# SiLU gate of the expert FFN rebuilt on Tanh with the half folded into the routing rows, two vector ops fewer per slice in the loop and one handshake fewer per slice, and the last query copy reordered

A Trainium2 kernel in raw Bass, reviewed for correctness before it was run.

## The reference

~~~python
import numpy as np
import jax
import jax.numpy as jnp
def _softmax(x, axis=-1):
    return jax.nn.softmax(x, axis=axis)
def _gelu(x):
    return jax.nn.gelu(x, approximate=True)
def _silu(x):
    return jax.nn.silu(x)
def _sigmoid(x):
    return jax.nn.sigmoid(x)
def _layernorm(x, axis=-1, eps=1e-05):
    m = jnp.mean(x, axis=axis, keepdims=True)
    v = jnp.var(x, axis=axis, keepdims=True)
    return (x - m) / jnp.sqrt(v + eps)
def _scatter_add(tgt, idx, src, axis=0):
    return tgt.at[idx].add(src)
def _segment_sum(src, seg, n):
    return jax.ops.segment_sum(src, seg, n)
kernel_name = 'mk_seq_postln_d1_jaxref_r8_0263f9'
def setup_inputs(seed: int=0):
    np.random.seed(seed)
    _w = jnp.asarray
    def _L0_attn_setup():
        import jax, jax.numpy as jnp
        import numpy as np
        HIDDEN = 128
        HEADS = 16
        BATCH = 2
        SEQ = 256
        key = jax.random.key(seed)
        k1, k2, k3 = jax.random.split(key, 3)
        x = jax.random.normal(k1, (BATCH, SEQ, HIDDEN), dtype=jnp.float32)
        w_qkv = jax.random.normal(k2, (3 * HIDDEN, HIDDEN), dtype=jnp.float32)
        w_o = jax.random.normal(k3, (HIDDEN, HIDDEN), dtype=jnp.float32)
        return {'x': x, 'w_qkv': w_qkv, 'w_o': w_o}
    _L0_attn_in = _L0_attn_setup()
    def _L0_ffn_setup():
        import jax, jax.numpy as jnp
        import numpy as np
        D_MODEL, D_FF, N_EXPERTS, TOP_K = (128, 256, 8, 2)
        B, S = (2, 256)
        key = jax.random.key(seed)
        ks = jax.random.split(key, 6)
        sd = 1.0 / np.sqrt(D_MODEL)
        sf = 1.0 / np.sqrt(D_FF)
        return {'x': jax.random.normal(ks[0], (B, S, D_MODEL), jnp.float32), 'router_w': jax.random.normal(ks[1], (N_EXPERTS, D_MODEL), jnp.float32) * sd, 'gate_w': jax.random.normal(ks[2], (N_EXPERTS, D_MODEL, D_FF), jnp.float32) * sd, 'gate_b': jnp.zeros((N_EXPERTS, D_FF), jnp.float32), 'up_w': jax.random.normal(ks[3], (N_EXPERTS, D_MODEL, D_FF), jnp.float32) * sd, 'up_b': jnp.zeros((N_EXPERTS, D_FF), jnp.float32), 'down_w': jax.random.normal(ks[4], (N_EXPERTS, D_FF, D_MODEL), jnp.float32) * sf, 'down_b': jnp.zeros((N_EXPERTS, D_MODEL), jnp.float32)}
    _L0_ffn_in = _L0_ffn_setup()
    _d = {'L0_attn_x': _L0_attn_in['x'], 'L0_attn_w_qkv': _L0_attn_in['w_qkv'], 'L0_attn_w_o': _L0_attn_in['w_o'], 'L0_ffn_router_w': _L0_ffn_in['router_w'], 'L0_ffn_gate_w': _L0_ffn_in['gate_w'], 'L0_ffn_gate_b': _L0_ffn_in['gate_b'], 'L0_ffn_up_w': _L0_ffn_in['up_w'], 'L0_ffn_up_b': _L0_ffn_in['up_b'], 'L0_ffn_down_w': _L0_ffn_in['down_w'], 'L0_ffn_down_b': _L0_ffn_in['down_b']}
    _x0 = _d['L0_attn_x']
    _d['L0_attn_x'] = jax.random.normal(jax.random.fold_in(jax.random.key(seed), 1), (1, 2048, 128), dtype=_x0.dtype)
    del _x0
    return _d
def reference(L0_attn_x, L0_attn_w_qkv, L0_attn_w_o, L0_ffn_router_w, L0_ffn_gate_w, L0_ffn_gate_b, L0_ffn_up_w, L0_ffn_up_b, L0_ffn_down_w, L0_ffn_down_b):
    def _L0_attn_ref(x, w_qkv, w_o):
        import jax, jax.numpy as jnp
        import numpy as np
        HIDDEN = 128
        HEADS = 16
        BATCH = 2
        SEQ = 256
        b, s, hid = x.shape
        heads = HEADS
        d = hid // heads
        qkv = x @ w_qkv.T * hid ** (-0.5)
        qkv = qkv.reshape(b, s, 3, heads, d)
        q = jnp.transpose(qkv[:, :, 0], (0, 2, 1, 3))
        k = jnp.transpose(qkv[:, :, 1], (0, 2, 1, 3))
        v = jnp.transpose(qkv[:, :, 2], (0, 2, 1, 3))
        scores = jnp.einsum('bhqd,bhkd->bhqk', q, k) * d ** (-0.5)
        attn = jax.nn.softmax(scores, axis=-1) * (s / np.sqrt(s - 1.0))
        out = jnp.einsum('bhqk,bhkd->bhqd', attn, v) * s ** (-0.5)
        out = jnp.transpose(out, (0, 2, 1, 3)).reshape(b, s, hid)
        return out @ w_o.T * hid ** (-0.5)
    def _L0_ffn_ref(x, router_w, gate_w, gate_b, up_w, up_b, down_w, down_b):
        import jax, jax.numpy as jnp
        import numpy as np
        D_MODEL, D_FF, N_EXPERTS, TOP_K = (128, 256, 8, 2)
        B, S = (2, 256)
        b, s, d = x.shape
        xf = x.reshape(b * s, d)
        n = xf.shape[0]
        router_logits = xf @ router_w.T
        probs = jax.nn.softmax(router_logits, axis=-1)
        topv, topi = jax.lax.top_k(probs, TOP_K)
        mask = jnp.zeros_like(probs).at[jnp.arange(n)[:, None], topi].set(1.0)
        probs = probs * mask
        probs = probs / (probs.sum(axis=-1, keepdims=True) + 1e-09)
        g = jnp.einsum('nd,edf->nef', xf, gate_w) + gate_b
        u = jnp.einsum('nd,edf->nef', xf, up_w) + up_b
        h = jax.nn.silu(g) * u
        expert_out = jnp.einsum('nef,efd->ned', h, down_w) + down_b
        y = jnp.einsum('ne,ned->nd', probs, expert_out)
        return y.reshape(b, s, d)
    x = L0_attn_x
    x = _layernorm(x + _L0_attn_ref(x, L0_attn_w_qkv, L0_attn_w_o), axis=-1)
    x = _layernorm(x + _L0_ffn_ref(x, L0_ffn_router_w, L0_ffn_gate_w, L0_ffn_gate_b, L0_ffn_up_w, L0_ffn_up_b, L0_ffn_down_w, L0_ffn_down_b), axis=-1)
    return x
_drawn_inputs = setup_inputs
def setup_inputs(seed=0):
    import zlib
    import numpy as np
    out = dict(_drawn_inputs(seed))
    spreads = {'L0_ffn_gate_b': (0.0, 0.1), 'L0_ffn_up_b': (0.0, 0.1), 'L0_ffn_down_b': (0.0, 0.1)}
    factors = {}
    for name, (base, spread) in spreads.items():
        noise = np.random.default_rng([zlib.crc32(name.encode()), seed]).standard_normal(out[name].shape)
        drawn = base * np.exp(spread * noise) if base else spread * noise
        out[name] = jnp.asarray(drawn.astype(out[name].dtype))
    for name, factor in factors.items():
        out[name] = (out[name] * factor).astype(out[name].dtype)
    return out
~~~

## The kernel before

This version passed the check below.

Parts that the change does not touch are left out, as marked.

~~~python
from contextlib import ExitStack
import concourse.bass as bass
from concourse import mybir
F32 = mybir.dt.float32
BF16 = mybir.dt.bfloat16
I32 = mybir.dt.int32
ALU = mybir.AluOpType
ACT = mybir.ActivationFunctionType
AX_X = mybir.AxisListType.X
P = 128
TOKENS = 2048
HID = 128
HEADS = 16
D = HID // HEADS
CHUNK = 512
CHUNKS = TOKENS // CHUNK
TILES = CHUNK // P
KEY_TILES = TOKENS // P
PAIRS = HEADS // 2
GROUPS = HEADS // 4
EXPERTS, D_FF = 8, 256
SLICES = EXPERTS * D_FF // P
SLOT_Q = (0, 0, 0, 1, 1, 1, 2)
SLOT_K = (0, 1, 2, 0, 1, 2, 0)
SLOTS = len(SLOT_Q)
SHIFT_ROW = SLOTS * D
ROWS = SHIFT_ROW + 3
HALF = 64
VW = D + 1
V_COLS = HEADS * VW + 32 - VW + 1
SCORE_SCALE = float(HID) ** -1.0 * float(D) ** -0.5
OUT_SCALE = (float(HID) ** -0.5) ** 2 * (TOKENS / (TOKENS - 1.0) ** 0.5) * float(TOKENS) ** -0.5
RAISE = 14464.0
REACH = 100.0 / SCORE_SCALE
LN_EPS = 1e-5
UNITS = GROUPS * KEY_TILES
HALVES = 2 * UNITS
ATTN_JOBS = GROUPS - 1
J_LAST_GROUP, J_ATTN_T, J_PROJ, J_X1T, J_ROUTER, J_PROBS_T, J_SLICE0 = range(7)
J_Y = J_SLICE0 + SLICES
FFN_JOBS = J_Y + 1
JOB_AT = {0: J_LAST_GROUP, 1: J_ATTN_T, 2: J_PROJ, 5: J_X1T, 6: J_ROUTER, 9: J_PROBS_T}
SLICE_AT = (12, 16, 18, 21, 24, 27, 32, 34, 37, 40, 43, 48, 50, 53, 56, 59)
LAST_DOWN_AT, Y_AT = 62, 63
ATTN_STEPS = 3
FFN_STEPS = 105
LOADS = SLOTS * 16
class Chain:
    def __init__(self, engine, sem, base):
        self.engine, self.sem, self.base, self.n = engine, sem, base, 0
    def link(self, instruction):
        instruction.then_inc(self.sem, 1)
        self.n += 1
        self.engine.wait_ge(self.sem, self.base + self.n)
def build_layer(nc, x, xT, wqkvT, woT, routerT, gate_w, gate_b, up_w, up_b, down_w, down_b,
                identity, head_of, rank, out, force_true_max=False):
    reach = -1.0 if force_true_max else REACH
    with ExitStack() as ctx:
        def sb(name, shape, dt=F32):
            return ctx.enter_context(nc.sbuf_tensor(name, shape, dt))
        def sem(name):
            return ctx.enter_context(nc.semaphore(name))
        xT_sb = sb("xT_sb", [P, TOKENS])
        wqkv_sb = sb("wqkv_sb", [P, 3 * HID])
        wo_sb = sb("wo_sb", [P, HID])
        router_sb = sb("router_sb", [P, EXPERTS])
        ident = sb("ident", [P, P])
        head_sum = sb("head_sum", [P, HEADS])
        head_sum_b = sb("head_sum_b", [P, HEADS], BF16)
        rank_sb = sb("rank_sb", [P, TILES, EXPERTS])
        gate_bias = sb("gate_bias", [P, SLICES])
        neg_gate_bias = sb("neg_gate_bias", [P, SLICES])
        up_bias = sb("up_bias", [P, SLICES])
        down_bias = sb("down_bias", [EXPERTS, HID])
        keys = sb("keys", [P, PAIRS, TOKENS], BF16)
        q_next = sb("q_next", [P, PAIRS, CHUNK], BF16)
        q_now = sb("q_now", [P, PAIRS, CHUNK], BF16)
        values = sb("values", [P, KEY_TILES, V_COLS])
        probs = sb("probs", [P, 2, 2, 2 * CHUNK])
        ones = sb("ones", [96, CHUNK], BF16)
        weights = sb("weights", [P, 3 * SLICES * P])
        gate_sb = weights[:, 0:SLICES * P]
        up_sb = weights[:, SLICES * P:2 * SLICES * P]
        down_sb = weights[:, 2 * SLICES * P:3 * SLICES * P].rearrange("p (s d) -> p s d", s=SLICES)
        shift = weights[0:HEADS, 0:TOKENS]
        shift_parts = weights[0:HEADS, TOKENS:TOKENS + 3 * TOKENS // 2].bitcast(BF16) \
            .rearrange("h (s n) -> h s n", s=3)
        shared = sb("shared", [P, 16 * CHUNK])
        parts = shared[:, 0:12 * CHUNK].bitcast(BF16).rearrange("p (i s n) -> p i s n", i=2 * CHUNKS, s=3)
        shift_rest = shared[0:HEADS, 0:TOKENS]
        route_rows = shared[:, 0:8 * CHUNK].rearrange("p (e n) -> p e n", e=EXPERTS)
        exp_gate = shared[:, 8 * CHUNK:10 * CHUNK].rearrange("p (i n) -> p i n", i=2)
        weighted = shared[:, 10 * CHUNK:12 * CHUNK].rearrange("p (i n) -> p i n", i=2)
        sigmoid = shared[:, 12 * CHUNK:13 * CHUNK]
        silu = shared[:, 13 * CHUNK:14 * CHUNK]
        hidden = shared[:, 14 * CHUNK:16 * CHUNK].rearrange("p (i n) -> p i n", i=2)
        squares = sb("squares", [P, 2, CHUNK], BF16)
        rest = sb("rest", [P, 2, CHUNK])
        norm_max = sb("norm_max", [HEADS, 2 * CHUNKS])
        key_sum = sb("key_sum", [P, CHUNKS])
        key_mean = sb("key_mean", [P, 1])
        key_mean2 = sb("key_mean2", [P, 1])
        kq_max = sb("kq_max", [HEADS, 3])
        lengths = sb("lengths", [HEADS, 3])
        key_reach = sb("key_reach", [HEADS, 1])
# ... lines 106 to 108 left out
        tile_max = sb("tile_max", [P, 2, 32])
        heads_raw = sb("heads_raw", [P, GROUPS, CHUNK])
        inv_sum = sb("inv_sum", [P, TILES, 4])
        attn = sb("attn", [P, TILES, HID])
# ... lines 113 to 117 left out
        var_eps = sb("var_eps", [P, TILES])
        minus_half = sb("minus_half", [P, TILES])
        eps = sb("eps", [P, TILES])
        rstd = sb("rstd", [P, TILES])
        x1 = sb("x1", [P, TILES, HID])
        x1T = sb("x1T", [P, CHUNK])
        small = sb("small", [P, 8, TILES])
        route = sb("route", [P, 8, TILES, EXPERTS])
        routeT = sb("routeT", [EXPERTS, CHUNK])
        yT = sb("yT", [P, CHUNK])
        result = sb("result", [P, TILES, HID])
        banks = ctx.enter_context(nc.psum_tensor("banks", [P, 8, CHUNK], F32))
        ACC, W0, W1, Y = 4, 5, 6, 7
        kq_dram = nc.dram_tensor("kq_parts", [2, 3, HID, TOKENS], BF16, kind="Internal").ap()
        shift_dram = nc.dram_tensor("shift_parts", [3, HEADS, TOKENS], BF16, kind="Internal").ap()
        route_dram = nc.dram_tensor("route_rows", [EXPERTS, CHUNK], F32, kind="Internal").ap()
        wqkv_loaded, consts_loaded = sem("wqkv_loaded"), sem("consts_loaded")
        xT_loaded = [sem(f"xT_loaded{c}") for c in range(CHUNKS)]
        weights_loaded = sem("weights_loaded")
        projected, squared = sem("projected"), sem("squared")
        parts_ready, norms_filled, norms_taken, norms_kept = sem("parts_ready"), sem("norms_filled"), sem("norms_taken"), sem("norms_kept")
        head_sum_ready, key_max_ready, bound_ready = sem("head_sum_ready"), sem("key_max_ready"), sem("bound_ready")
        mean_ready, mean_filled, lengths_ready = sem("mean_ready"), sem("mean_filled"), sem("lengths_ready")
        parts_stored = sem("parts_stored")
        keys_loaded = [sem("keys_loaded0"), sem("keys_loaded1")]
        slots_loaded = [sem("slots_loaded0"), sem("slots_loaded1")]
        shift_loaded = [sem("shift_loaded0"), sem("shift_loaded1")]
        values_cleared, v_filled, values_ready = sem("values_cleared"), sem("v_filled"), sem("values_ready")
        ones_ready, flag_ready, shift_ready, shift_stored = sem("ones_ready"), sem("flag_ready"), sem("shift_ready"), sem("shift_stored")
        q_cleared, shift_zeroed, tile_max_cleared = sem("q_cleared"), sem("shift_zeroed"), sem("tile_max_cleared")
        setup_step = sem("setup_step")
        max_filled, max_taken, max_chunk_used, max_q_loaded, max_chunk_loaded, max_step = sem("max_filled"), sem("max_taken"), sem("max_chunk_used"), sem("max_q_loaded"), sem("max_chunk_loaded"), sem("max_step")
        scores_ready, exp_done, pv_done, acc_taken = sem("scores_ready"), sem("exp_done"), sem("pv_done"), sem("acc_taken")
        q_ready, attn_filled, attn_freed, attn_step = sem("q_ready"), sem("attn_filled"), sem("attn_freed"), sem("attn_step")
        ffn_filled, ffn_freed, ffn_step = sem("ffn_filled"), sem("ffn_freed"), sem("ffn_step")
        x_loaded, stats_taken, var_ready, eps_added, rstd_ready, x1_ready = sem("x_loaded"), sem("stats_taken"), sem("var_ready"), sem("eps_added"), sem("rstd_ready"), sem("x1_ready")
        logits_ready, router_exp, route_ready, route_stored, route_loaded = sem("logits_ready"), sem("router_exp"), sem("route_ready"), sem("route_stored"), sem("route_loaded")
        gate_exp, h_ready, down_done, y_filled, y_taken = sem("gate_exp"), sem("h_ready"), sem("down_done"), sem("y_filled"), sem("y_taken")
        result_ready, result_stored = sem("result_ready"), sem("result_stored")
        def load_slots(engine, chunk0, half, done):
            for j, part in enumerate(SLOT_Q):
                src = kq_dram[1, part, half * HALF:(half + 1) * HALF, bass.ds(chunk0, CHUNK)]
                engine.dma_start(q_next[half * HALF + j * D:half * HALF + (j + 1) * D, :, :],
                                 src.rearrange("(g d) n -> d g n", d=D)).then_inc(done, 16)
        def load_shift(engine, chunk0, half):
            row = half * HALF + SHIFT_ROW
            engine.dma_start(q_next[row:row + 3, :, :],
# ... lines 165 to 175 left out
        KEYS_LOADED = (2 * SLOTS + 1) * 16
        PARTS_STORED = 2 * CHUNKS * 16
        block = ctx.enter_context(nc.Block())
        @block.sync
        def _(sp):
# ... lines 181 to 184 left out
            for dst, src in ((head_sum[:], head_of), (ident[:], identity), (wo_sb[:], woT),
                             (router_sb[:], routerT), (rank_sb[:], rank), (gate_bias[:], gate_b),
                             (up_bias[:], up_b), (down_bias[:], down_b)):
                sp.dma_start(dst, src).then_inc(consts_loaded, 16)
# ... lines 189 to 203 left out
            with sp.If(true_max != 0):
                sp.wait_ge(slots_loaded[0], LOADS)
                sp.wait_ge(slots_loaded[1], LOADS)
                sp.sem_inc(max_chunk_loaded, 1)
                for n, c in enumerate((1, 2, 3, 0)):
                    sp.wait_ge(max_chunk_used, n + 1)
                    load_slots(sp, c * CHUNK, 0, max_q_loaded)
                    load_slots(sp, c * CHUNK, 1, max_q_loaded)
                    sp.wait_ge(max_q_loaded, (n + 1) * 2 * LOADS)
                    sp.sem_inc(max_chunk_loaded, 1)
                sp.wait_ge(max_q_loaded, 4 * 2 * LOADS)
            sp.wait_ge(shift_ready, 1)
            sp.dma_start(shift_dram.rearrange("s h n -> h s n"), shift_parts).then_inc(shift_stored, 16)
            sp.wait_ge(shift_stored, 16)
            load_shift(sp, 0, 0)
            sp.dma_start(gate_sb.rearrange("p (e f) -> p e f", e=EXPERTS), gate_w.rearrange("e p f -> p e f")) \
                .then_inc(weights_loaded, 16)
            sp.dma_start(up_sb.rearrange("p (e f) -> p e f", e=EXPERTS), up_w.rearrange("e p f -> p e f")) \
                .then_inc(weights_loaded, 16)
            sp.dma_start(down_sb, down_w.rearrange("e (s p) d -> p (e s) d", p=P)).then_inc(weights_loaded, 16)
            def next_queries(c, chunk):
                sp.wait_ge(q_ready, GROUPS * (c + 1))
                load_slots(sp, chunk * CHUNK, 0, slots_loaded[0])
                load_shift(sp, chunk * CHUNK, 0)
            def route_and_result(f):
                sp.wait_ge(route_ready, f + 1)
                sp.dma_start(route_dram, routeT[:]).then_inc(route_stored, 16)
                sp.wait_ge(route_stored, 16 * (f + 1))
                sp.dma_start(route_rows, route_dram.partition_broadcast(P)).then_inc(route_loaded, 16)
                sp.wait_ge(result_ready, f + 1)
                sp.dma_start(out[bass.ds(f * CHUNK, CHUNK), :].rearrange("(t p) c -> p t c", p=P),
                             result[:]).then_inc(result_stored, 16)
            def next_x(f):
                sp.wait_ge(stats_taken, 2 * f - 1)
                sp.dma_start(x_res[:], x[bass.ds(f * CHUNK, CHUNK), :].rearrange("(t p) c -> p t c", p=P)) \
                    .then_inc(x_loaded, 16)
# ... lines 240 to 247 left out
        def _(pool):
# ... lines 249 to 269 left out
            def next_queries(c, chunk):
                pool.wait_ge(q_ready, GROUPS * (c + 1))
                load_slots(pool, chunk * CHUNK, 1, slots_loaded[1])
                load_shift(pool, chunk * CHUNK, 1)
            def norms(f):
                for n in range(2):
                    pool.wait_ge(var_ready, 2 * f + n + 1)
                    nc.gpsimd.tensor_tensor(var_eps[:], mean_var[:, :, 1], eps[:], ALU.add).then_inc(eps_added, 1)
                    pool.wait_ge(eps_added, 2 * f + n + 1)
                    nc.gpsimd.tensor_tensor(rstd[:], var_eps[:], minus_half[:], ALU.pow).then_inc(rstd_ready, 1)
            next_queries(0, 1)
            with pool.Fori(1, CHUNKS) as c:
                next_queries(c, (c + 1) % CHUNKS)
                norms(c - 1)
            norms(CHUNKS - 1)
        @block.scalar
        def _(act):
            act.wait_ge(consts_loaded, 16 * 8)
            nc.scalar.mul(neg_gate_bias[:], gate_bias[:], -1.0)
            nc.scalar.copy(head_sum_b[:], head_sum[:]).then_inc(head_sum_ready, 1)
            def keep_norms(i):
                act.wait_ge(norms_taken, i + 1)
                nc.scalar.copy(shift[:, (i - CHUNKS) * CHUNK:(i - CHUNKS + 1) * CHUNK], banks[0:HEADS, W0 + i % 2, :]) \
                    .then_inc(norms_kept, 1)
            for i in range(2 * CHUNKS):
                act.wait_ge(projected, i + 1)
                nc.scalar.activation(parts[:, i, 0, :], banks[:, i % 4, :], ACT.Copy,
                                     accum_out=key_sum[:, i:i + 1] if i < CHUNKS else None)
                if i >= 2:
                    act.wait_ge(norms_filled, i - 1)
# ... lines 300 to 305 left out
            nc.scalar.activation(lengths[:], kq_max[:], ACT.Sqrt).then_inc(lengths_ready, 1)
            nc.scalar.activation(shift, shift, ACT.Sqrt, scale=kq_max[:, 0:1]).then_inc(bound_ready, 1)
            act.wait_ge(values_cleared, 2)
            for b in range(4):
# ... lines 310 to 313 left out
            def exp_half(c, j):
# ... lines 315 to 319 left out
                nc.scalar.activation(probs[:, u % 2, j % 2, :], banks[:, pair:pair + 2, :].rearrange("p b n -> p (b n)"),
                                     ACT.Exp, scale=SCORE_SCALE).then_inc(exp_done, 1)
            def router_exp_step(f):
                act.wait_ge(logits_ready, f + 1)
                nc.scalar.activation(route[:, 1], route[:, 0], ACT.Exp).then_inc(router_exp, 1)
            def gate_step(f, s, tail):
                act.wait_ge(ffn_filled, FFN_JOBS * f + (J_SLICE0 + s + 1))
                if s >= 2:
                    act.wait_ge(ffn_freed, FFN_JOBS * (f + 1) + (J_SLICE0 + s - 1))
                bank = (W0, 0, 2)[s % 3] if tail else W0
                if tail:
                    nc.scalar.activation(exp_gate[:, s % 2, :], banks[:, bank, :], ACT.Silu,
                                         bias=gate_bias[:, s:s + 1]).then_inc(gate_exp, 1)
                else:
                    nc.scalar.activation(exp_gate[:, s % 2, :], banks[:, bank, :], ACT.Exp,
                                         bias=neg_gate_bias[:, s:s + 1], scale=-1.0).then_inc(gate_exp, 1)
            def attention(c, with_ffn):
                for u in range(UNITS):
                    exp_half(c, 2 * u)
                    exp_half(c, 2 * u + 1)
                    if with_ffn:
                        if JOB_AT.get(u) == J_ROUTER:
                            router_exp_step(c - 1)
                        if u in SLICE_AT:
                            gate_step(c - 1, SLICE_AT.index(u), False)
# ... lines 345 to 347 left out
            router_exp_step(CHUNKS - 1)
            for s in range(SLICES):
                gate_step(CHUNKS - 1, s, True)
        @block.vector
        def _(dve):
            chain = Chain(dve, setup_step, 0)
            def max_norms(i):
                dve.wait_ge(norms_filled, i + 1)
                nc.vector.tensor_reduce(norm_max[:, i:i + 1], banks[0:HEADS, W0 + i % 2, :], AX_X, ALU.max) \
                    .then_inc(norms_taken, 1)
            for i in range(2 * CHUNKS):
                dve.wait_ge(squared, i + 1)
                chain.link(nc.vector.tensor_tensor(rest[:, i % 2, :], banks[:, i % 4, :], parts[:, i, 0, :], ALU.subtract))
                chain.link(nc.vector.tensor_copy(parts[:, i, 1, :], rest[:, i % 2, :]))
                nc.vector.tensor_tensor(parts[:, i, 2, :], rest[:, i % 2, :], parts[:, i, 1, :], ALU.subtract) \
                    .then_inc(parts_ready, 1)
                if i >= 1:
                    max_norms(i - 1)
                if i == CHUNKS:
                    chain.link(nc.vector.tensor_reduce(key_mean[:], key_sum[:], AX_X, ALU.add))
                    nc.vector.scalar_tensor_tensor(out=key_mean2[:], in0=key_mean[:], scalar=1.0 / TOKENS ** 2,
                                                   in1=key_mean[:], op0=ALU.mult, op1=ALU.mult).then_inc(mean_ready, 1)
            max_norms(2 * CHUNKS - 1)
            dve.wait_ge(norms_taken, 2 * CHUNKS)
# ... lines 372 to 413 left out
            with dve.Else():
                nc.vector.tensor_scalar(shift_parts[:, 0, :], shift, RAISE, -1.0, ALU.max, ALU.mult) \
                    .then_inc(shift_ready, 1)
            def copy_queries(group):
                pairs = slice(2 * group, 2 * group + 2)
                nc.vector.tensor_copy(q_now[:, pairs, :], q_next[:, pairs, :]).then_inc(q_ready, 1)
# ... lines 420 to 428 left out
            for group in range(GROUPS):
                copy_queries(group)
            def normalise(group, freed, chain):
                raw = banks[:, W0, :].rearrange("p (t h v) -> p t h v", t=TILES, v=32)
                chain.link(nc.vector.reciprocal(inv_sum[:].unsqueeze(3), raw[:, :, :, D:VW]))
# ... lines 434 to 439 left out
                ins.then_inc(freed, 1)
            def layernorm(f, which, dst, chain, ready):
                for t in range(TILES):
                    ins = nc.vector.bn_stats(stats[:, t, :], before_ln[:, t, :])
                chain.link(ins)
                dve.sem_inc(stats_taken, 1)
                for t in range(TILES):
                    ins = nc.vector.bn_aggr(mean_var[:, t, :], stats[:, t, :])
# ... lines 448 to 450 left out
                for t in range(TILES):
                    ins = nc.vector.tensor_scalar(dst[:, t, :], before_ln[:, t, :], mean_var[:, t, 0:1], rstd[:, t:t + 1],
                                                  ALU.subtract, ALU.mult)
                ins.then_inc(ready, 1)
            def ffn_job(f, job, chain, tail):
                dve.wait_ge(ffn_filled, FFN_JOBS * f + (job + 1))
                w0, w1 = banks[:, W0, :], banks[:, W1, :]
                if job == J_LAST_GROUP:
                    normalise(GROUPS - 1, ffn_freed, chain)
                elif job == J_ATTN_T:
                    nc.vector.tensor_copy(attnT[:], w1).then_inc(ffn_freed, 1)
                elif job == J_PROJ:
                    dve.wait_ge(x_loaded, 16 * (f + 1))
                    ins = nc.vector.scalar_tensor_tensor(
                        out=before_ln[:].rearrange("p t c -> p (t c)"), in0=w0, scalar=OUT_SCALE,
                        in1=x_res[:].rearrange("p t c -> p (t c)"), op0=ALU.mult, op1=ALU.add)
                    ins.then_inc(ffn_freed, 1)
                    dve.wait_ge(ffn_freed, FFN_JOBS * (f + 1) + (job + 1))
                    layernorm(f, 0, x1, chain, x1_ready)
                elif job == J_X1T:
                    nc.vector.tensor_copy(x1T[:], w1).then_inc(ffn_freed, 1)
                elif job == J_ROUTER:
                    router(f, chain)
                elif job == J_PROBS_T:
                    nc.vector.tensor_copy(routeT[:], banks[0:EXPERTS, W1, :]).then_inc(ffn_freed, 1)
                    dve.wait_ge(ffn_freed, FFN_JOBS * (f + 1) + (job + 1))
                    dve.sem_inc(route_ready, 1)
                elif job == J_Y:
                    nc.vector.tensor_tensor(before_ln[:].rearrange("p t c -> p (t c)"), w0,
                                            x1[:].rearrange("p t c -> p (t c)"), ALU.add).then_inc(ffn_freed, 1)
                    dve.wait_ge(ffn_freed, FFN_JOBS * (f + 1) + (job + 1))
                    dve.wait_ge(result_stored, 16 * (f + 1))
                    layernorm(f, 1, result, chain, result_ready)
            def router(f, chain):
                logits = banks[:, W0, 0:TILES * EXPERTS].rearrange("p (t e) -> p t e", e=EXPERTS)
                def wide(column):
                    return small[:, column, :].unsqueeze(2).broadcast_to([P, TILES, EXPERTS])
                def reduce(column, src, op):
                    chain.link(nc.vector.tensor_reduce(small[:, column, :], src, AX_X, op))
                def elementwise(dst, a, b, op):
                    chain.link(nc.vector.tensor_tensor(route[:, dst], a, b, op))
                reduce(0, logits, ALU.max)
                nc.vector.tensor_tensor(route[:, 0], logits, wide(0), ALU.subtract).then_inc(ffn_freed, 1)
                dve.wait_ge(ffn_freed, FFN_JOBS * (f + 1) + (J_ROUTER + 1))
                dve.sem_inc(logits_ready, 1)
                dve.wait_ge(router_exp, f + 1)
                reduce(1, route[:, 1], ALU.add)
                chain.link(nc.vector.reciprocal(small[:, 2, :], small[:, 1, :]))
                elementwise(2, route[:, 1], wide(2), ALU.mult)
                reduce(3, route[:, 2], ALU.max)
                elementwise(3, route[:, 2], wide(3), ALU.is_equal)
                elementwise(3, route[:, 3], rank_sb[:], ALU.mult)
                reduce(4, route[:, 3], ALU.max)
                elementwise(4, rank_sb[:], wide(4), ALU.is_equal)
                chain.link(nc.vector.scalar_tensor_tensor(
                    out=route[:, 5], in0=route[:, 4], scalar=-2.0, in1=route[:, 2], op0=ALU.mult, op1=ALU.add))
                reduce(3, route[:, 5], ALU.max)
                elementwise(3, route[:, 5], wide(3), ALU.is_equal)
                elementwise(3, route[:, 3], rank_sb[:], ALU.mult)
                reduce(4, route[:, 3], ALU.max)
                elementwise(6, rank_sb[:], wide(4), ALU.is_equal)
                elementwise(6, route[:, 6], route[:, 4], ALU.add)
                elementwise(6, route[:, 6], route[:, 2], ALU.mult)
                reduce(5, route[:, 6], ALU.add)
                chain.link(nc.vector.tensor_scalar(small[:, 6, :], small[:, 5, :], 1e-9, None, ALU.add))
                chain.link(nc.vector.reciprocal(small[:, 7, :], small[:, 6, :]))
                nc.vector.tensor_tensor(route[:, 7], route[:, 6], wide(7), ALU.mult).then_inc(h_ready, 1)
            def ffn_slice(f, s, chain, tail):
                bank = (W0, 0, 2)[s % 3] if tail else W0
                gate, up = banks[:, bank, :], banks[:, bank + 1, :]
                e = exp_gate[:, s % 2, :]
                dve.wait_ge(gate_exp, SLICES * f + (s + 1))
                dve.wait_ge(ffn_filled, FFN_JOBS * f + (J_SLICE0 + s + 1))
                if tail:
                    act_out = e
                else:
                    chain.link(nc.vector.tensor_scalar(sigmoid, e, 1.0, None, ALU.add))
                    chain.link(nc.vector.reciprocal(sigmoid, sigmoid))
                    chain.link(nc.vector.scalar_tensor_tensor(out=silu, in0=gate, scalar=gate_bias[:, s:s + 1],
                                                              in1=sigmoid, op0=ALU.add, op1=ALU.mult))
                    act_out = silu
                nc.vector.scalar_tensor_tensor(out=hidden[:, s % 2, :], in0=up, scalar=up_bias[:, s:s + 1], in1=act_out,
                                               op0=ALU.add, op1=ALU.mult).then_inc(ffn_freed, 1)
                dve.wait_ge(ffn_freed, FFN_JOBS * (f + 1) + (J_SLICE0 + s + 1))
                if s == 0:
                    dve.wait_ge(route_loaded, 16 * (f + 1))
                dve.wait_ge(down_done, SLICES * f + (s + 1))
                nc.vector.tensor_tensor(weighted[:, s % 2, :], hidden[:, s % 2, :], route_rows[:, s // 2, :], ALU.mult) \
                    .then_inc(h_ready, 1)
            def take_y(f):
                dve.wait_ge(y_filled, f + 1)
                nc.vector.tensor_copy(yT[:], banks[:, Y, :]).then_inc(y_taken, 1)
            def attention(c, with_ffn):
                attn_chain = Chain(dve, attn_step, ATTN_STEPS * c)
                ffn_chain = Chain(dve, ffn_step, FFN_STEPS * (c - 1)) if with_ffn else None
                for u in range(UNITS):
                    if with_ffn:
                        if u in JOB_AT:
# ... lines 549 to 553 left out
                            ffn_job(c - 1, J_Y, ffn_chain, False)
                    if u % KEY_TILES == 1 and u > KEY_TILES:
                        dve.wait_ge(attn_filled, ATTN_JOBS * c + u // KEY_TILES)
                        normalise(u // KEY_TILES - 1, attn_freed, attn_chain)
                    if u % KEY_TILES == KEY_TILES - 1:
                        group = u // KEY_TILES
                        dve.wait_ge(scores_ready, HALVES * c + 2 * (u + 1))
                        if group == 0:
                            queries_loaded(c + 2)
                        copy_queries(group)
                        dve.wait_ge(pv_done, UNITS * c + (u + 1))
                        nc.vector.tensor_copy(heads_raw[:, group, :], banks[:, ACC, :]).then_inc(acc_taken, 1)
                if with_ffn:
                    assert ffn_chain.n <= FFN_STEPS, ffn_chain.n
                    dve.sem_inc(ffn_step, FFN_STEPS - ffn_chain.n) if ffn_chain.n < FFN_STEPS else None
                assert attn_chain.n == ATTN_STEPS, attn_chain.n
            attention(0, False)
            with dve.Fori(1, CHUNKS) as c:
                attention(c, True)
            f = CHUNKS - 1
            tail_chain = Chain(dve, ffn_step, FFN_STEPS * f)
            for job in range(J_SLICE0):
                ffn_job(f, job, tail_chain, True)
            for s in range(SLICES):
                ffn_slice(f, s, tail_chain, True)
            take_y(f)
            ffn_job(f, J_Y, tail_chain, True)
        @block.tensor
        def _(pe):
# ... lines 583 to 591 left out
            for i in range(2 * CHUNKS):
                if i < CHUNKS:
                    pe.wait_ge(xT_loaded[i], 16)
                else:
                    pe.wait_ge(parts_ready, i - 3)
                    pe.wait_ge(squared, i - 3)
# ... lines 598 to 641 left out
            def scores(c, j):
# ... lines 643 to 645 left out
                if k == 0 and j % 2 == 0:
                    pe.wait_ge(q_ready, GROUPS * c + (group + 1))
                if j >= 2 or not isinstance(c, int):
                    pe.wait_ge(exp_done, HALVES * c + (j - 1))
# ... lines 650 to 654 left out
            def weigh_values(c, u):
                group, k = u // KEY_TILES, u % KEY_TILES
                pe.wait_ge(exp_done, HALVES * c + 2 * (u + 1))
                if k == 0 and (group > 0 or not isinstance(c, int)):
                    pe.wait_ge(acc_taken, GROUPS * c + group)
                for strip in range(4):
                    half, side = strip // 2, strip % 2
# ... lines 662 to 666 left out
                ins.then_inc(pv_done, 1)
            def transpose4(bank, src_of_tile, rows=P):
                for t in range(TILES):
                    ins = nc.tensor.transpose(banks[0:rows, bank, t * P:(t + 1) * P], src_of_tile(t), ident[:])
                return ins
            def untranspose_group(c, group, filled):
                pe.wait_ge(acc_taken, GROUPS * c + (group + 1))
                transpose4(W0, lambda t: heads_raw[:, group, t * P:(t + 1) * P]).then_inc(filled, 1)
            def ffn_job(f, job, c=None):
                freed = FFN_JOBS * (f + 1)
                if job == J_LAST_GROUP:
                    pe.wait_ge(ffn_freed, freed)
                    pe.wait_ge(attn_freed, ATTN_JOBS * (f + 1))
                    untranspose_group(f, GROUPS - 1, ffn_filled)
                elif job == J_ATTN_T:
                    pe.wait_ge(ffn_freed, freed + (J_LAST_GROUP + 1))
                    transpose4(W1, lambda t: attn[:, t, :]).then_inc(ffn_filled, 1)
                elif job == J_PROJ:
                    pe.wait_ge(ffn_freed, freed + (J_ATTN_T + 1))
                    for t in range(TILES):
                        ins = nc.tensor.matmul(banks[:, W0, t * P:(t + 1) * P], attnT[:, t * P:(t + 1) * P], wo_sb[:],
                                               start=True, stop=True)
                    ins.then_inc(ffn_filled, 1)
                elif job == J_X1T:
                    pe.wait_ge(x1_ready, f + 1)
                    transpose4(W1, lambda t: x1[:, t, :]).then_inc(ffn_filled, 1)
                elif job == J_ROUTER:
                    pe.wait_ge(ffn_freed, freed + (J_X1T + 1))
                    for t in range(TILES):
                        ins = nc.tensor.matmul(banks[:, W0, t * EXPERTS:(t + 1) * EXPERTS], x1T[:, t * P:(t + 1) * P],
                                               router_sb[:], start=True, stop=True)
                    ins.then_inc(ffn_filled, 1)
                elif job == J_PROBS_T:
                    pe.wait_ge(h_ready, (SLICES + 1) * f + 1)
                    transpose4(W1, lambda t: route[:, 7, t, :], rows=EXPERTS).then_inc(ffn_filled, 1)
                elif job == J_Y:
                    pe.wait_ge(y_taken, f + 2)
                    pe.wait_ge(ffn_freed, freed + J_Y)
                    transpose4(W0, lambda t: yT[:, t * P:(t + 1) * P]).then_inc(ffn_filled, 1)
            def gate_up(f, s, tail):
                bank = (W0, 0, 2)[s % 3] if tail else W0
                back = 3 if tail and s >= 3 else 1
                if not (tail and s in (1, 2)):
                    pe.wait_ge(ffn_freed, FFN_JOBS * (f + 1) + (J_SLICE0 + s - back + 1))
                if s == 0:
                    pe.wait_ge(weights_loaded, 48)
                for w, b in ((gate_sb, bank), (up_sb, bank + 1)):
                    ins = nc.tensor.matmul(banks[:, b, :], w[:, s * P:(s + 1) * P], x1T[:], start=True, stop=True)
                ins.then_inc(ffn_filled, 1)
            def down(f, s):
                if s == 0:
                    pe.wait_ge(y_taken, f + 1)
                pe.wait_ge(h_ready, (SLICES + 1) * f + (s + 2))
                nc.tensor.matmul(banks[:, Y, :], down_sb[:, s, :], weighted[:, s % 2, :],
                                 start=(s == 0), stop=False).then_inc(down_done, 1)
                if s == SLICES - 1:
                    nc.tensor.matmul(banks[:, Y, :], down_bias[:], routeT[:], start=False, stop=True) \
                        .then_inc(y_filled, 1)
            def attention(c, with_ffn):
                scores(c, 0)
                scores(c, 1)
                for u in range(UNITS):
# ... lines 729 to 732 left out
                    if with_ffn:
# ... lines 734 to 740 left out
                        if u == LAST_DOWN_AT:
                            down(c - 1, SLICES - 1)
                        if u == Y_AT:
                            ffn_job(c - 1, J_Y)
                    if u % KEY_TILES == 1 and u > KEY_TILES:
                        if with_ffn:
                            before = sum(a <= u for a in SLICE_AT)
                            pe.wait_ge(ffn_freed, FFN_JOBS * c + (J_SLICE0 + before))
                        elif u > 2 * KEY_TILES:
                            pe.wait_ge(attn_freed, u // KEY_TILES - 1)
# ... lines 751 to 768 left out
_FORCE_TRUE_MAX = False
def kernel(**inputs):
# ... lines 771 to 775 left out
    arrays = {
# ... lines 777 to 789 left out
        "rank": _np.tile(_np.arange(EXPERTS, 0, -1, dtype=_np.float32), (P, TILES, 1)),
# ... lines 791 to 793 left out
    args = [nc.dram_tensor(k, v.shape, mybir.dt.from_np(v.dtype), kind="ExternalInput").ap() for k, v in arrays.items()]
    out = nc.dram_tensor("out", (TOKENS, HID), F32, kind="ExternalOutput").ap()
# ... lines 796 to 799 left out
~~~

## The change

The change computes silu(g) as g·(1+tanh(g/2))/2, so the gate uses the same activation in the loop and in the tail and drops the reciprocal. The factor one half is folded into a second copy of the transposed routing weights, `half_routeT`, which is broadcast to all partitions, while the down bias keeps the full `routeT`. Each slice becomes three fused vector ops ending in `weighted`, whose completion both frees the PSUM banks and releases the down matmul, so `hidden` and `h_ready` go away. The last group's query copy moves behind the accumulator evacuation so that the next chunk's FFN can start sooner.

~~~diff
--- before.py
+++ after.py
@@ -68,9 +68,9 @@
         head_sum = sb("head_sum", [P, HEADS])
         head_sum_b = sb("head_sum_b", [P, HEADS], BF16)
         rank_sb = sb("rank_sb", [P, TILES, EXPERTS])
         gate_bias = sb("gate_bias", [P, SLICES])
-        neg_gate_bias = sb("neg_gate_bias", [P, SLICES])
+        half_gate_bias = sb("half_gate_bias", [P, SLICES])
         up_bias = sb("up_bias", [P, SLICES])
         down_bias = sb("down_bias", [EXPERTS, HID])
         keys = sb("keys", [P, PAIRS, TOKENS], BF16)
         q_next = sb("q_next", [P, PAIRS, CHUNK], BF16)
@@ -88,13 +88,12 @@
         shared = sb("shared", [P, 16 * CHUNK])
         parts = shared[:, 0:12 * CHUNK].bitcast(BF16).rearrange("p (i s n) -> p i s n", i=2 * CHUNKS, s=3)
         shift_rest = shared[0:HEADS, 0:TOKENS]
         route_rows = shared[:, 0:8 * CHUNK].rearrange("p (e n) -> p e n", e=EXPERTS)
-        exp_gate = shared[:, 8 * CHUNK:10 * CHUNK].rearrange("p (i n) -> p i n", i=2)
+        gate_tanh = shared[:, 8 * CHUNK:10 * CHUNK].rearrange("p (i n) -> p i n", i=2)
         weighted = shared[:, 10 * CHUNK:12 * CHUNK].rearrange("p (i n) -> p i n", i=2)
         sigmoid = shared[:, 12 * CHUNK:13 * CHUNK]
         silu = shared[:, 13 * CHUNK:14 * CHUNK]
-        hidden = shared[:, 14 * CHUNK:16 * CHUNK].rearrange("p (i n) -> p i n", i=2)
         squares = sb("squares", [P, 2, CHUNK], BF16)
         rest = sb("rest", [P, 2, CHUNK])
         norm_max = sb("norm_max", [HEADS, 2 * CHUNKS])
         key_sum = sb("key_sum", [P, CHUNKS])
@@ -123,8 +122,9 @@
         x1T = sb("x1T", [P, CHUNK])
         small = sb("small", [P, 8, TILES])
         route = sb("route", [P, 8, TILES, EXPERTS])
         routeT = sb("routeT", [EXPERTS, CHUNK])
+        half_routeT = sb("half_routeT", [EXPERTS, CHUNK])
         yT = sb("yT", [P, CHUNK])
         result = sb("result", [P, TILES, HID])
         banks = ctx.enter_context(nc.psum_tensor("banks", [P, 8, CHUNK], F32))
         ACC, W0, W1, Y = 4, 5, 6, 7
@@ -151,9 +151,9 @@
         q_ready, attn_filled, attn_freed, attn_step = sem("q_ready"), sem("attn_filled"), sem("attn_freed"), sem("attn_step")
         ffn_filled, ffn_freed, ffn_step = sem("ffn_filled"), sem("ffn_freed"), sem("ffn_step")
         x_loaded, stats_taken, var_ready, eps_added, rstd_ready, x1_ready = sem("x_loaded"), sem("stats_taken"), sem("var_ready"), sem("eps_added"), sem("rstd_ready"), sem("x1_ready")
         logits_ready, router_exp, route_ready, route_stored, route_loaded = sem("logits_ready"), sem("router_exp"), sem("route_ready"), sem("route_stored"), sem("route_loaded")
-        gate_exp, h_ready, down_done, y_filled, y_taken = sem("gate_exp"), sem("h_ready"), sem("down_done"), sem("y_filled"), sem("y_taken")
+        tanh_ready, weights_chosen, down_done, y_filled, y_taken = sem("tanh_ready"), sem("weights_chosen"), sem("down_done"), sem("y_filled"), sem("y_taken")
         result_ready, result_stored = sem("result_ready"), sem("result_stored")
         def load_slots(engine, chunk0, half, done):
             for j, part in enumerate(SLOT_Q):
                 src = kq_dram[1, part, half * HALF:(half + 1) * HALF, bass.ds(chunk0, CHUNK)]
@@ -226,9 +226,9 @@
                 load_slots(sp, chunk * CHUNK, 0, slots_loaded[0])
                 load_shift(sp, chunk * CHUNK, 0)
             def route_and_result(f):
                 sp.wait_ge(route_ready, f + 1)
-                sp.dma_start(route_dram, routeT[:]).then_inc(route_stored, 16)
+                sp.dma_start(route_dram, half_routeT[:]).then_inc(route_stored, 16)
                 sp.wait_ge(route_stored, 16 * (f + 1))
                 sp.dma_start(route_rows, route_dram.partition_broadcast(P)).then_inc(route_loaded, 16)
                 sp.wait_ge(result_ready, f + 1)
                 sp.dma_start(out[bass.ds(f * CHUNK, CHUNK), :].rearrange("(t p) c -> p t c", p=P),
@@ -284,9 +284,9 @@
             norms(CHUNKS - 1)
         @block.scalar
         def _(act):
             act.wait_ge(consts_loaded, 16 * 8)
-            nc.scalar.mul(neg_gate_bias[:], gate_bias[:], -1.0)
+            nc.scalar.mul(half_gate_bias[:], gate_bias[:], 0.5)
             nc.scalar.copy(head_sum_b[:], head_sum[:]).then_inc(head_sum_ready, 1)
             def keep_norms(i):
                 act.wait_ge(norms_taken, i + 1)
                 nc.scalar.copy(shift[:, (i - CHUNKS) * CHUNK:(i - CHUNKS + 1) * CHUNK], banks[0:HEADS, W0 + i % 2, :]) \
@@ -326,14 +326,10 @@
                 act.wait_ge(ffn_filled, FFN_JOBS * f + (J_SLICE0 + s + 1))
                 if s >= 2:
                     act.wait_ge(ffn_freed, FFN_JOBS * (f + 1) + (J_SLICE0 + s - 1))
                 bank = (W0, 0, 2)[s % 3] if tail else W0
-                if tail:
-                    nc.scalar.activation(exp_gate[:, s % 2, :], banks[:, bank, :], ACT.Silu,
-                                         bias=gate_bias[:, s:s + 1]).then_inc(gate_exp, 1)
-                else:
-                    nc.scalar.activation(exp_gate[:, s % 2, :], banks[:, bank, :], ACT.Exp,
-                                         bias=neg_gate_bias[:, s:s + 1], scale=-1.0).then_inc(gate_exp, 1)
+                nc.scalar.activation(gate_tanh[:, s % 2, :], banks[:, bank, :], ACT.Tanh,
+                                     bias=half_gate_bias[:, s:s + 1], scale=0.5).then_inc(tanh_ready, 1)
             def attention(c, with_ffn):
                 for u in range(UNITS):
                     exp_half(c, 2 * u)
                     exp_half(c, 2 * u + 1)
@@ -471,11 +467,11 @@
                     nc.vector.tensor_copy(x1T[:], w1).then_inc(ffn_freed, 1)
                 elif job == J_ROUTER:
                     router(f, chain)
                 elif job == J_PROBS_T:
+                    nc.vector.tensor_scalar(half_routeT[:], banks[0:EXPERTS, W1, :], 0.5, None, ALU.mult) \
+                        .then_inc(route_ready, 1)
                     nc.vector.tensor_copy(routeT[:], banks[0:EXPERTS, W1, :]).then_inc(ffn_freed, 1)
-                    dve.wait_ge(ffn_freed, FFN_JOBS * (f + 1) + (job + 1))
-                    dve.sem_inc(route_ready, 1)
                 elif job == J_Y:
                     nc.vector.tensor_tensor(before_ln[:].rearrange("p t c -> p (t c)"), w0,
                                             x1[:].rearrange("p t c -> p (t c)"), ALU.add).then_inc(ffn_freed, 1)
                     dve.wait_ge(ffn_freed, FFN_JOBS * (f + 1) + (job + 1))
@@ -513,31 +509,23 @@
                 elementwise(6, route[:, 6], route[:, 2], ALU.mult)
                 reduce(5, route[:, 6], ALU.add)
                 chain.link(nc.vector.tensor_scalar(small[:, 6, :], small[:, 5, :], 1e-9, None, ALU.add))
                 chain.link(nc.vector.reciprocal(small[:, 7, :], small[:, 6, :]))
-                nc.vector.tensor_tensor(route[:, 7], route[:, 6], wide(7), ALU.mult).then_inc(h_ready, 1)
+                nc.vector.tensor_tensor(route[:, 7], route[:, 6], wide(7), ALU.mult).then_inc(weights_chosen, 1)
             def ffn_slice(f, s, chain, tail):
                 bank = (W0, 0, 2)[s % 3] if tail else W0
                 gate, up = banks[:, bank, :], banks[:, bank + 1, :]
-                e = exp_gate[:, s % 2, :]
-                dve.wait_ge(gate_exp, SLICES * f + (s + 1))
-                dve.wait_ge(ffn_filled, FFN_JOBS * f + (J_SLICE0 + s + 1))
-                if tail:
-                    act_out = e
-                else:
-                    chain.link(nc.vector.tensor_scalar(sigmoid, e, 1.0, None, ALU.add))
-                    chain.link(nc.vector.reciprocal(sigmoid, sigmoid))
-                    chain.link(nc.vector.scalar_tensor_tensor(out=silu, in0=gate, scalar=gate_bias[:, s:s + 1],
-                                                              in1=sigmoid, op0=ALU.add, op1=ALU.mult))
-                    act_out = silu
-                nc.vector.scalar_tensor_tensor(out=hidden[:, s % 2, :], in0=up, scalar=up_bias[:, s:s + 1], in1=act_out,
-                                               op0=ALU.add, op1=ALU.mult).then_inc(ffn_freed, 1)
-                dve.wait_ge(ffn_freed, FFN_JOBS * (f + 1) + (J_SLICE0 + s + 1))
                 if s == 0:
                     dve.wait_ge(route_loaded, 16 * (f + 1))
+                dve.wait_ge(tanh_ready, SLICES * f + (s + 1))
+                chain.link(nc.vector.scalar_tensor_tensor(out=sigmoid, in0=gate_tanh[:, s % 2, :], scalar=1.0,
+                                                          in1=route_rows[:, s // 2, :], op0=ALU.add, op1=ALU.mult))
+                dve.wait_ge(ffn_filled, FFN_JOBS * f + (J_SLICE0 + s + 1))
+                chain.link(nc.vector.scalar_tensor_tensor(out=silu, in0=gate, scalar=gate_bias[:, s:s + 1],
+                                                          in1=sigmoid, op0=ALU.add, op1=ALU.mult))
                 dve.wait_ge(down_done, SLICES * f + (s + 1))
-                nc.vector.tensor_tensor(weighted[:, s % 2, :], hidden[:, s % 2, :], route_rows[:, s // 2, :], ALU.mult) \
-                    .then_inc(h_ready, 1)
+                nc.vector.scalar_tensor_tensor(out=weighted[:, s % 2, :], in0=up, scalar=up_bias[:, s:s + 1], in1=silu,
+                                               op0=ALU.add, op1=ALU.mult).then_inc(ffn_freed, 1)
             def take_y(f):
                 dve.wait_ge(y_filled, f + 1)
                 nc.vector.tensor_copy(yT[:], banks[:, Y, :]).then_inc(y_taken, 1)
             def attention(c, with_ffn):
@@ -559,11 +547,14 @@
                         group = u // KEY_TILES
                         dve.wait_ge(scores_ready, HALVES * c + 2 * (u + 1))
                         if group == 0:
                             queries_loaded(c + 2)
-                        copy_queries(group)
+                        if group < GROUPS - 1:
+                            copy_queries(group)
                         dve.wait_ge(pv_done, UNITS * c + (u + 1))
                         nc.vector.tensor_copy(heads_raw[:, group, :], banks[:, ACC, :]).then_inc(acc_taken, 1)
+                        if group == GROUPS - 1:
+                            copy_queries(group)
                 if with_ffn:
                     assert ffn_chain.n <= FFN_STEPS, ffn_chain.n
                     dve.sem_inc(ffn_step, FFN_STEPS - ffn_chain.n) if ffn_chain.n < FFN_STEPS else None
                 assert attn_chain.n == ATTN_STEPS, attn_chain.n
@@ -696,9 +687,9 @@
                         ins = nc.tensor.matmul(banks[:, W0, t * EXPERTS:(t + 1) * EXPERTS], x1T[:, t * P:(t + 1) * P],
                                                router_sb[:], start=True, stop=True)
                     ins.then_inc(ffn_filled, 1)
                 elif job == J_PROBS_T:
-                    pe.wait_ge(h_ready, (SLICES + 1) * f + 1)
+                    pe.wait_ge(weights_chosen, f + 1)
                     transpose4(W1, lambda t: route[:, 7, t, :], rows=EXPERTS).then_inc(ffn_filled, 1)
                 elif job == J_Y:
                     pe.wait_ge(y_taken, f + 2)
                     pe.wait_ge(ffn_freed, freed + J_Y)
@@ -715,9 +706,9 @@
                 ins.then_inc(ffn_filled, 1)
             def down(f, s):
                 if s == 0:
                     pe.wait_ge(y_taken, f + 1)
-                pe.wait_ge(h_ready, (SLICES + 1) * f + (s + 2))
+                pe.wait_ge(ffn_freed, FFN_JOBS * (f + 1) + (J_SLICE0 + s + 1))
                 nc.tensor.matmul(banks[:, Y, :], down_sb[:, s, :], weighted[:, s % 2, :],
                                  start=(s == 0), stop=False).then_inc(down_done, 1)
                 if s == SLICES - 1:
                     nc.tensor.matmul(banks[:, Y, :], down_bias[:], routeT[:], start=False, stop=True) \
~~~

## The check

The check is the build for the chip, then a run in the instruction-level simulator with its race detector on. The run must end, and the outputs must be finite and agree with the reference within bounds. The ways it can end:

A. it passes
B. a data race: two accesses to the same memory (SBUF, PSUM or DRAM) that nothing orders, a PSUM bank conflict among them
C. a semaphore race: a wait that different increments can meet, or an increment or clear that is not ordered with a wait and can change what the wait sees
D. deadlock or hang: instructions wait on each other for ever, whether the build finds the cycle, the simulator stops, or the run times out
E. NaN or inf turns up in an output or on the way
F. wrong values: finite, but they differ from the reference by more than the check allows
G. a read of memory that was never written or still holds another tile's data, or an access out of bounds
H. the build refuses the kernel: no space, an operand or instruction that the hardware rules do not allow, or a check of the builder such as low-precision accumulation
I. the chip stops the program with an error

## The review, before the run

**Algebra.** ACT produces tanh(0.5·g + 0.5·gb), from `bias=half_gate_bias[:, s:s + 1], scale=0.5`. DVE forms (tanh+1)·(p/2), then (g+gb)·that, then (up+ub)·that. The result is p·silu(g+gb)·(up+ub). The bias matmul still reads the unhalved `routeT`. Large negative gates cost only fp32 rounding, and nothing overflows.

**`ffn_freed` counts.** There is still one increment per job, 6 + 16 + 1 = 23 = `FFN_JOBS`. In `J_PROBS_T` only the `routeT` copy increments it, and it follows the `half_routeT` op that reads the same bank. PE's `gate_up(0)` waits for `J_SLICE0` = 6, so W1 is not overwritten early. `down(s)` waits for `J_SLICE0 + s + 1`, exactly the increment on `weighted`.

**Deadlock from the later free.** `ffn_freed(s)` now also needs the `down_done` wait. The count 16f+s+1 fits two initial credits, so it means `down(s-2)`.
- In the loop, `LAST_DOWN_AT` issues only slice 15, so PE runs `down(s-1)` around `gate_up(s)`. `gate_up(s+1)` therefore needs only a down already issued.
- The extra PE waits at u = 17, 33, 49 have `before` = 2, 7, 12. They need slices 1, 6 and 11, hence downs no later than 4 and 9, issued at u = 27 and 43.
- In the tail, `gate_up(s)` needs `freed(s-3)`, hence `down(s-5)`. A lag of up to four slices is safe. The tail's PE order is not shown, and this place deserves the least trust.

**`route_loaded` moved earlier.** SP needs only `route_ready`, raised at u = 9. DVE already blocked on this wait inside slice 0, and SP's load needs nothing that stands behind that wait, so no cycle is added.

**`gate_tanh`.** ACT refills slot s%2 after `ffn_freed` of slice s-2, which follows DVE's read. Slots 0 and 1 of a new chunk are covered through `ffn_filled`, since PE first waited for the earlier jobs.

**`sigmoid`, `silu`, `weighted`.** The first two ops are chain-linked, which covers both read-after-writes. `weighted(s)`, which reads `silu`, has no self-wait behind it. Before `silu(s+1)` overwrites it, DVE waits on the linked `sigmoid(s+1)`, a later op of the same in-order engine. The unchanged `rest` buffer uses the same pattern. `weighted[s%2]` is guarded by `down_done`.

**`half_routeT`, `routeT`, `route_rows`.** The store waits on the increment attached to the producing op. The next write comes after DVE waited for `route_loaded`, which follows `route_stored` on SP. `routeT` is reused only after `take_y`. `route_rows` reads are linked before the next `route_ready`.

**PSUM banks.** DVE reads `gate` after `tanh_ready` and after `ffn_filled`, so ACT and PE are finished with that bank. Tail pairs (5,6), (0,1), (2,3) are disjoint. Each vector op has at most one PSUM input, as the Trainium skill's PSUM page requires.

**Other counts.** `weights_chosen` rises once per chunk against f+1. `tanh_ready` rises 16 times per chunk against 16f+s+1. Visible FFN chain links fall from about 71 to 55, under 105, and the remainder is padded by `sem_inc`. The tail chain has no cap.

**Query copy.** The group 3 copy still follows the `scores_ready` wait for all 128 halves. It touches only pairs 6 and 7, and `q_ready` still rises by four per chunk. Loaders wait for all four, so `q_next` is not overwritten. `pv_done` does not depend on this copy.

**Space and build.** `half_routeT` adds 2 KiB per partition. Visible tensors total about 177,000 bytes, below the roughly 208 KiB that the skill's SBUF page gives as usable. The `tensor_scalar` and `scalar_tensor_tensor` forms already occur elsewhere in the kernel. Tanh is a listed activation function.

**Uninitialised reads.** All 8×512 elements of `half_routeT` are written, and `half_gate_bias` takes the place of `neg_gate_bias` with the same ordering.

Chances: A 92%, B 2%, C 1%, D 2%, E 0.5%, F 1%, G 0.5%, H 0.8%, I 0.2%.

Forecast: A

## The result

The version passed the check.

## Why

The result is a bare pass; no earlier try and no run with a part left out is shown. The explanation below rests on the lines, and each broken variant named is not run.

**The factor one half.** Tanh is applied to 0.5·(g + gate bias), since both `scale=0.5` and `half_gate_bias` carry the half. The outer half enters once, through `sp.dma_start(route_dram, half_routeT[:])`. The bias matmul reads the full `routeT`. Storing `routeT` would double the gated part of every expert output; halving `routeT` as well would halve the down bias.

**One increment for two readers.** `weighted` is now the op that raises `ffn_freed`, and it is the last reader of `up`. `gate` is read one op earlier, in the linked `silu` op. So one count frees both banks for `gate_up` and releases `down`, whose wait `FFN_JOBS * (f + 1) + (J_SLICE0 + s + 1)` is first met by the increment of slice s. Had the increment stayed on an op before `weighted`, `down` could read the buffer before it was written. The total stays 6 + 16 + 1 = 23 per chunk.

**The new dependency.** In DVE's code the `down_done` wait stands before the op that raises `ffn_freed`; in PE's code `gate_up(s+1)` in the loop, and `gate_up(s+3)` in the tail, waits for that increment. PE must therefore have issued the needed `down` first. If `down_done` starts two ahead, as two slots of `weighted` suggest, slice s needs `down(s-2)`. `LAST_DOWN_AT` issues only slice 15, which fits a lag of one slice. A PE order that delayed the downs far enough would hang. The initial value and PE's slice order are in lines left out, so the pass supports this reading without displaying it.

**`gate_tanh`.** For s ≥ 2, ACT waits for `J_SLICE0 + s - 1`, which is slice s-2 freed. DVE's read of that slot was linked before. Slots 0 and 1 of a new chunk follow `ffn_filled`, which PE raises only after the previous chunk's jobs were freed.

**Routing rows.** `route_ready` is raised by the op that writes `half_routeT`, so SP cannot store early. `dve.wait_ge(route_loaded, 16 * (f + 1))` now precedes the first read of `route_rows`, in the `sigmoid` op. Left in its old place, behind the work on the gate, it would have allowed that op to read the previous chunk's rows or bytes still being written. The same wait shows that the store has finished, so the next chunk may rewrite `half_routeT`. `routeT` is written before slice 0's increment, and `take_y` waits for the matmul that reads it last.

**DVE scratch.** `sigmoid` and `silu` are each linked before the next op reads them. The overwrite of `silu` in the next slice comes behind the linked `sigmoid` op of that slice.

**Query copy.** The group 3 copy still follows the `scores_ready` wait for its group. `q_ready` still rises by four per chunk, and the `pv_done` wait now ahead of the copy is served by work that does not need it.

**Not settled.** The numerical margin and any gain in time are not shown.

## On a chip

The pass does not show how far the chip's table-driven Tanh differs from the simulator's, nor what the activation-table loads cost. The Trainium skill's page "ScalarE: Activation LUTs" lists tanh with exp in one table set and gives tanh a tighter fit budget than exp, which favours this change. No chip run is shown.

## The review in hindsight

The forecast was right. The step that decided it was the one headed "Deadlock from the later free": the review saw that `ffn_freed` now also stands behind `down_done` and counted how far PE's downs may lag, including the waits at u = 17, 33 and 49 with `before` = 2, 7 and 12. Following the half through `half_routeT` and `routeT` closed the main numerical risk. The moved `route_loaded` wait was examined as a possible cycle; the review did not say that it must stand ahead of the new first reader of `route_rows`, which the code does satisfy.

One real flaw is uneven certainty. "PE runs `down(s-1)` around `gate_up(s)`" and the downs "issued at u = 27 and 43" are stated as facts, although they are inferred from `LAST_DOWN_AT` and `SLICE_AT`; the issuing lines are left out, as is the initial value of `down_done`. The review marked only the tail's order as hidden. The loop's order deserved the same mark.

## What to carry to other kernels

When a change moves a "buffer free" increment to a later instruction, list every wait that now stands before it and check that none of the work those waits need stands behind the wait for the free. When one increment replaces two, check that it sits on the last reader of the old data and the writer of the new. When a constant factor moves into a shared operand, follow every other consumer of that operand, and move load waits ahead of the new first reader.
